# A change to a kernel

A Trainium2 kernel in raw Bass. Each change is traced through the code before it is run; then its result is given, and at the end why.

## The inputs

From the reference program:

~~~python
kernel_name = 'mk_gnn_preln_d2_gnn_r8_21e7b8'
~~~

The reference program's inputs, by name, type and shape:

~~~text
x: float32 [12500, 256]
src: int32 [200000]
dst: int32 [200000]
edge_weight: float32 [200000]
edge_weight1: float32 [200000, 1]
L0_gnn_weight: float32 [256, 256]
L1_gnn_Wq: float32 [256, 256]
L1_gnn_bq: float32 [256]
L1_gnn_Wk: float32 [256, 256]
L1_gnn_bk: float32 [256]
L1_gnn_Wv: float32 [256, 256]
L1_gnn_bv: float32 [256]
L1_gnn_Wo: float32 [256, 256]
L1_gnn_bo: float32 [256]
~~~

## The kernel

This version passes the check below. Parts that the changes do not touch are left out, as marked.

~~~python
from contextlib import ExitStack
import numpy as np
import concourse.bass as bass
from concourse import mybir
P = 128
N = 12500
E = 200000
D = 256
NH = 8
NB = 98
NLAST = N - (NB - 1) * P
T = 1563
J = T + NB - 1
# ... lines 14 to 25 stand in the diff
AX = mybir.AxisListType
class Engine:
    def __init__(self, sem):
        self.sem = sem
        self.count = 0
        self.todo = []
        self.seen = {}
    def waits(self, tokens):
        for t in tokens:
            if t is None:
                continue
            sem, value = t
            if self.seen.get(id(sem), 0) < value:
                self.seen[id(sem)] = value
                self.todo.append(lambda e, sem=sem, value=value: e.wait_ge(sem, value))
    def op(self, fn, *tokens):
        self.waits(tokens)
        self.count += 1
        sem = self.sem
        self.todo.append(lambda e: fn(e).then_inc(sem, 1))
        return (sem, self.count)
    def do(self, fn, *tokens):
        self.waits(tokens)
        self.todo.append(fn)
class Slot:
# ... lines 51 to 53 left out
    def dma(self, eng, fn, *tokens):
        eng.waits(tokens)
        self.count += 16
        sem = self.sem
        eng.todo.append(lambda e: fn(e).then_inc(sem, 16))
# ... lines 59 to 62 left out
def build(nc, x, src, dst, edge_weight, weight, Wq, bq, Wk, bk, Wv, bv, Wo, bo, out, dump=None):
    def dram(name, shape, dt=F32):
        return nc.dram_tensor(name, shape, dt, kind="Internal").ap()
    fields = dram("fields", (JP, 5 * P))
    starts = dram("starts", (JP, P))
    dvec = dram("dvec", (8, JP))
    ivec = dram("ivec", (8, JP), I32)
# ... lines 70 to 75 left out
    kvt = dram("kvt", (NB * P, KVW))
    qt = dram("qt", (NB * P, D))
    x1t = dram("x1t", (NB * P, D))
    with ExitStack() as top:
        top.enter_context(nc.allow_non_contiguous_dma(reason="vectors of one element per partition"))
        def mksem(name):
            return top.enter_context(nc.semaphore(name))
        def sb(stack, name, shape, dt=F32):
            return stack.enter_context(nc.sbuf_tensor(name, shape, dt))
        psum = [top.enter_context(nc.psum_tensor(f"ps{i}", [P, 512], F32)) for i in range(8)]
# ... lines 86 to 95 left out
        def phase(name, program, slots, kept=always):
            with ExitStack() as stack:
                eng = {k: Engine(mksem(f"{name}_{k}")) for k in ("pe", "dve", "act", "pool", "sp")}
                slot = {}
                used = [0, 0]
                for k, n in slots.items():
                    q = k in by_pool
                    while len(kept[q]) < used[q] + n:
                        kept[q].append(Slot(mksem(f"{name}_dma{int(q)}_{len(kept[q])}")))
                    slot[k] = kept[q][used[q]:used[q] + n]
                    used[q] += n
                program(stack, eng, slot)
                block = stack.enter_context(nc.Block())
                for key, deco in (("pe", block.tensor), ("dve", block.vector), ("act", block.scalar),
                                  ("pool", block.gpsimd), ("sp", block.sync)):
                    def run(e, todo=eng[key].todo):
                        for fn in todo:
                            fn(e)
                    deco(run)
        def four(kept, e, name):
            if "regs" not in kept:
                kept["regs"] = [e.alloc_register(f"{name}{i}") for i in range(4)]
            return kept["regs"]
        def bcast(ap, n):
            return ap.rearrange("p (a b) -> p a b", a=1).to_broadcast([P, n, ap.shape[-1]])
# ... lines 121 to 127 left out
        def histogram(stack, en, keyT, ready, name, more=None):
            pe, dve = en["pe"], en["dve"]
            hot = sb(stack, f"hot{name}", [P, 3, W, P], BF16)
            C = sb(stack, f"C{name}", [P, JP])
# ... lines 132 to 148 left out
            scan = None
            for k in range(4):
                n = min(512, T - 512 * k)
                first = scan is None
                scan = dve.op(lambda e, k=k, n=n, first=first: e.tensor_tensor_scan(
# ... lines 154 to 169 left out
        def ranks(stack, en, keyT, ready, name):
            dve = en["dve"]
            C, _, _, t_C = histogram(stack, en, keyT, ready, name)
# ... lines 173 to 180 left out
            def one(t):
# ... lines 182 to 184 left out
            def two(t):
# ... lines 186 to 226 left out
        def start(stack, en, sl):
# ... lines 228 to 232 left out
            ds = sb(stack, "ds", [P, 1])
# ... lines 234 to 236 left out
            t1 = dve.op(lambda e: e.tensor_scalar(ident[:, :], inti[:, :], 0.0, None, ALU.is_equal), a)
# ... lines 238 to 258 left out
            sp.waits([c.token for c in sl["cp"]])
        phase("start", start, {"cp": 3, "ld": 3})
        def sort_pass(k):
            def program(stack, en, sl):
# ... lines 263 to 300 left out
                done = [s.token for s in sl["sc"]]
# ... lines 302 to 313 left out
                sp.waits(done)
# ... lines 315 to 318 left out
        def prep(stack, en, sl):
# ... lines 320 to 380 left out
            for q in (pe, dve, act, pool, sp):
                q.waits([dt, t_fields, prev[0], prev[1]])
            first.close()
            crow = sb(stack, "crow", [P, 13, P])
            def stats():
# ... lines 386 to 391 left out
                for b in range(NB):
                    act.op(lambda e, b=b: e.activation(h[:, b, :], h[:, b, :], ACT.Relu, bias=sc[:, 2, b:b + 1],
                                                       scale=sc[:, 1, b:b + 1]), (dve.sem, dve.count))
# ... lines 395 to 405 left out
            sp.waits([dt, gen.token])
# ... lines 407 to 414 left out
        def l0a(stack, en, sl):
# ... lines 416 to 418 left out
            NT = 20
# ... lines 420 to 426 left out
            with ExitStack() as pre:
                tidx = sb(pre, "tidx", [P, 13], I32)
                bbc = sb(pre, "bbc", [P, JP])
                dl = sb(pre, "dl0", [P, JP])
                si = sb(pre, "si", [P, JP], I32)
                fg = sb(pre, "fg", [P, 2, 5 * P])
# ... lines 433 to 436 left out
                fgfree = [None] * 2
                psfree = [None] * 4
# ... lines 439 to 462 left out
                b4 = dve.op(lambda e: e.tensor_copy(si[:, :], sT[:, :]), psfree[2])
                b4 = dve.op(lambda e: e.tensor_scalar(si[:, :], si[:, :], 7, None, ALU.logical_shift_right), b4)
                b5 = dve.op(lambda e: e.tensor_copy(sdig[:, :], si[:, :]), b4)
            for q in (pe, dve, act, pool, sp):
                q.waits([b3, b5, *psfree, *fgfree, g])
            Ob = sb(stack, "Ob0", [P, 2, W, P], BF16)
            Os = sb(stack, "Os0", [P, 2, W, P], BF16)
            OT = sb(stack, "OT0", [P, NT, P])
# ... lines 471 to 482 left out
            tb = gen.dma(sp, lambda e: e.dma_start(basebc[:, :], bvec.to_broadcast([P, P])), g)
# ... lines 484 to 492 left out
            obtok, ostok, otok, hetok, hedone, rktok, scaled, ranked = ({} for _ in range(8))
# ... lines 494 to 497 left out
            def onehots(w):
                n = min(W, J - w * W)
                j0 = w * W
                obtok[w] = dve.op(lambda e: e.tensor_tensor(
                    Ob[:, w % 2, 0:n, :], bcast(iotab[:, :], n), rows_of(dloc[:, j0:j0 + n]), ALU.is_equal),
                    otok.get((j0 - W) // 4 - 1))
                ostok[w] = dve.op(lambda e: e.tensor_tensor(
                    Os[:, w % 2, 0:n, :], bcast(iotab[:, :], n), rows_of(sdig[:, j0:j0 + n]), ALU.is_equal),
                    ranked.get(j0 - W - 1))
            def columns(j):
                if j >= J:
                    return
                psb = psum[0][:, :].bitcast(BF16)
                w = j // W
                for i in range(4):
                    t = pe.op(lambda e, i=i: e.transpose(psb[:, i * P:(i + 1) * P], Ob[:, w % 2, j % W + i, :],
                                                         identb[:, :]), obtok[w], bank[0])
                bank[0] = otok[j // 4] = act.op(lambda e: e.copy(
                    OT[:, j % NT:j % NT + 4, :], psb[:, 0:4 * P].rearrange("p (j n) -> p j n", n=P)), t,
                    hedone.get(j - NT + 3))
            def products(j):
                if j % 4 == 0:
                    m = min(4, J - j)
                    def ld(e):
                        r = four(vals, e, "l0a")
                        e.load(r[:m], brow[0:1, j:j + m])
                        vals["v"] = [e.snap(x, min_val=0, max_val=NB - 1) for x in r[:m]]
# ... lines 525 to 532 left out
            def weigh(j):
                k = 1 + j % 3
                scaled[j] = bank[k] = act.op(lambda e: e.activation(mt[:, j % NM, 0:D], psum[k][:, 0:D], ACT.Copy,
                                                                    scale=wT[:, j:j + 1]),
# ... lines 537 to 541 left out
                if j % W == W - 1 or j == J - 1:
                    w = j // W
                    n = j % W + 1
                    j0 = w * W
# ... lines 546 to 565 left out
            pool.waits(mfree)
            sp.waits([dt, t_z])
        phase("l0a", l0a, {"gen": 1, "gen2": 1, "fg": 2, "cg": 2, "ms": 3 * W})
        hstack.close()
        def l0b(stack, en, sl):
            pe, dve, act, pool, sp = (en[k] for k in ("pe", "dve", "act", "pool", "sp"))
            (gen,) = sl["gen"]
            acc = sb(stack, "acc0", [P, NB, D])
# ... lines 574 to 590 left out
            O = sb(part, "O1", [P, 2, W, P])
# ... lines 592 to 611 left out
            ofree = [None] * 2
            vs, vd = {}, {}
            mtok, otok, ptok = {}, {}, {}
            S = {"acc": None}
            sp.waits([g])
            dve.waits([az, k])
            def load(w):
                for j in range(w * W, min(J, (w + 1) * W)):
                    if j % 4 == 0:
                        n = min(4, J - j)
                        def lds(e, j=j, n=n):
                            r = four(vs, e, "l0s")
                            e.load(r[:n], rows[0:1, 0, j:j + n])
                            vs["v"] = [e.snap(x, min_val=0, max_val=T - 1) for x in r[:n]]
                        sp.do(lds)
                    mtok[j] = sl["m"][j % NM].dma(sp, lambda e, j=j: e.dma_start(
                        mt[:, j % NM, :], msgs[bass.ds(vs["v"][j % 4] * P, P), :]), mfree[j % NM])
            def onehots(w):
                if w >= NW:
                    return
                j0 = w * W
                n = min(W, J - j0)
                s0 = j0 % NM
                a = dve.op(lambda e: e.tensor_tensor(sl8[:, w % 2, 0:n], mt[:, s0:s0 + n, D], bbc[:, j0:j0 + n],
                                                     ALU.subtract), *[mtok[j] for j in range(j0, j0 + n)])
                otok[w] = dve.op(lambda e: e.tensor_tensor(
                    O[:, w % 2, 0:n, :], bcast(iota[:, :], n), rows_of(sl8[:, w % 2, 0:n]), ALU.is_equal),
                    a, ofree[w % 2])
# ... lines 640 to 646 left out
            def add(j):
                if j % 4 == 0:
                    n = min(4, J - j)
                    def ld(e):
                        r = four(vd, e, "l0d")
                        e.load(r[:n], rows[0:1, 1, j:j + n])
                        vd["v"] = [e.snap(x, min_val=0, max_val=NB - 1) for x in r[:n]]
                    dve.do(ld)
                def fn(e):
                    t = acc[:, bass.ds(vd["v"][j % 4], 1), :].rearrange("p a b -> p (a b)")
                    return e.tensor_tensor(t, t, psum[j % 4][:, 0:D], ALU.add)
                S["acc"] = bank[j % 4] = dve.op(fn, ptok.pop(j), S["acc"])
# ... lines 659 to 669 left out
            for q in (pe, dve, act, pool, sp):
                q.waits([last, t_w, bt, *t_wt, *mfree])
# ... lines 672 to 687 left out
            def x_product(b):
                for f in range(2):
                    m[b] = pe.op(lambda e, f=f: e.matmul(psum[b % 4][:, 0:D], lhsT=acc[:, b, f * P:(f + 1) * P],
                                                         rhs=wts[:, f, :], start=(f == 0), stop=(f == 1)), bank[b % 4])
            def x_add(b):
                a[b] = bank[b % 4] = xfree[b % NX] = dve.op(lambda e: e.tensor_tensor(
                    acc[:, b, :], xt[:, b % NX, :], psum[b % 4][:, 0:D], ALU.add), m[b], l[b])
            def x_stats(b):
                sfree[b % 4] = dve.op(lambda e: e.bn_stats(stt[:, b % 4, :], acc[:, b, :]), a[b], sfree[b % 4])
                sl["st"][b % 4].dma(sp, lambda e: e.dma_start(x1t[b * P:(b + 1) * P, :], acc[:, b, :]), a[b],
# ... lines 698 to 700 left out
            pipeline([x_load, lambda b: None, lambda b: None, x_product, x_add, x_stats, x_aggr], NB)
            nrm = norm_all(dve, act, mv, sc, epst, *sfree, t_eps)
            NY = 3
# ... lines 704 to 706 left out
            kvo = sb(stack, "kvo", [P, NY, KVW])
# ... lines 708 to 712 left out
            ofree = [None] * NY
            def h_norm(b):
                s = b % NY
                hd[b] = act.op(lambda e: e.activation(ht[:, s, :], acc[:, b, :], ACT.Relu, bias=sc[:, 2, b:b + 1],
                                                      scale=sc[:, 1, b:b + 1]), nrm, hfree[s])
            def h_turn(b):
# ... lines 719 to 724 left out
                cp[b] = bank[k] = act.op(lambda e: e.copy(hT[:, b % NY, :], psum[k][:, 0:D]), tr[b], hTfree[b % NY])
# ... lines 726 to 737 left out
            def h_out(b):
                s = b % NY
                k, k2 = 2 + b % 2, 4 + b % 3
                a1 = bank[k] = dve.op(lambda e: e.tensor_tensor(qo[:, s, :], psum[k][:, 0:D], bias[:, 0, :], ALU.add),
                                      qm[b], ofree[s])
                dve.op(lambda e: e.tensor_tensor(kvo[:, s, 0:D], psum[k2][:, 0:D], bias[:, 1, :], ALU.add),
                       km[b], t_one)
                a3 = bank[k2] = dve.op(lambda e: e.tensor_tensor(
                    kvo[:, s, D:KVW].rearrange("p (h d) -> p h d", h=NH)[:, :, 0:32],
                    psum[k2][:, D:2 * D].rearrange("p (h d) -> p h d", h=NH),
                    bias[:, 2, :].rearrange("p (h d) -> p h d", h=NH), ALU.add))
                o = sl["qo"][s]
                o.dma(sp, lambda e: e.dma_start(qt[b * P:(b + 1) * P, :], qo[:, s, :]), a1)
                ofree[s] = o.dma(sp, lambda e: e.dma_start(kvt[b * P:(b + 1) * P, :], kvo[:, s, :]), a3)
            pipeline([h_norm, h_turn, h_products, h_out], NB)
            sp.waits(ofree + [q.token for q in sl["st"]])
        phase("l0b", l0b, {"gen": 1, "m": 3 * W, "w": 3, "x": 6, "st": 4, "qo": 3})
        def l1(stack, en, sl):
            pe, dve, act, pool, sp = (en[k] for k in ("pe", "dve", "act", "pool", "sp"))
            (gen,) = sl["gen"]
            acc = sb(stack, "acc2", [P, NB, NH, 33])
# ... lines 759 to 771 stand in the diff
                tidx = sb(pre, "tidx2", [P, 13], I32)
                same = sb(pre, "same", [P, JP + 1])
                tmp = sb(pre, "tmpI", [P, JP], I32)
                dl = sb(pre, "dl", [P, JP])
                fg = sb(pre, "fg2", [P, 2, 5 * P])
                g = gen.dma(sp, lambda e: e.dma_start(tidx[:, :], ivec[0:1, :].rearrange("a (c p) -> p (a c)", p=P)))
                g = gen.dma(sp, lambda e: e.dma_start(same[:, 1:JP + 1], dvec[3:4, :].to_broadcast([P, JP])))
                fgfree = [None] * 2
                psfree = [None] * 2
                for c in range(13):
                    s = c % 2
                    lf = sl["fg"][s].dma(pool, lambda e, c=c, s=s: e.indirect_dma_start(
                        fg[:, s, :], None, fields, bass.IndirectOffsetOnAxis(ap=tidx[:, c:c + 1], axis=0)),
                        g, fgfree[s])
                    for i, (dstt, k) in enumerate(((dl, 1), (sI, 0), (FT, 3), (LT, 4))):
                        a = pe.op(lambda e, i=i, s=s, k=k: e.transpose(psum[i % 2][:, 0:P],
                                                                       fg[:, s, k * P:(k + 1) * P], ident[:, :]),
                                  lf, psfree[i % 2])
# ... lines 790 to 798 stand in the diff
                    fgfree[s] = a
                a = dve.op(lambda e: e.scalar_tensor_tensor(
                    out=dloc[:, :], in0=same[:, 1:JP + 1], scalar=-float(P), in1=dl[:, :], op0=ALU.mult,
                    op1=ALU.add), psfree[0], psfree[1], g)
                m = dve.op(lambda e: e.memset(same[:, 0:1], -1.0), g)
                t = dve.op(lambda e: e.tensor_copy(tmp[:, :], same[:, 1:JP + 1]), g)
                r0 = dve.op(lambda e: e.tensor_copy(irow[0:1, :], tmp[0:1, :]), t)
# ... lines 806 to 822 stand in the diff
            PM = sb(stack, "PM", [64, P])
            PL = sb(stack, "PL", [P, W, 9])
            absent = sb(stack, "absent", [P, W])
            val = sb(stack, "val", [P, NH, W])
            D0 = sb(stack, "D0", [P, 2, NH, W])
# ... lines 828 to 837 stand in the diff
            dve.waits([az])
            kvfree = [None] * NK
            ofree = [None] * NOF
# ... lines 841 to 848 stand in the diff
            S = {"carry": t_carry, "d0": t_d0}
            def onehots(w):
                n = min(W, J - w * W)
                j0 = w * W
                obtok[w] = dve.op(lambda e: e.tensor_tensor(
                    Ob[:, w % 2, 0:n, :], bcast(iotab[:, :], n),
                    dloc[:, j0:j0 + n].rearrange("p (j a) -> p j a", a=1).to_broadcast([P, n, P]), ALU.is_equal),
                    obfree[w % 2])
            def columns(j):
                if j >= J:
                    return
                psb = psum[0][:, :].bitcast(BF16)
                w = j // W
                for i in range(4):
                    t = pe.op(lambda e, i=i: e.transpose(psb[:, i * P:(i + 1) * P], Ob[:, w % 2, j % W + i, :],
                                                         identb[:, :]), obtok[w], S.get("otp"))
                S["otp"] = otok[j // 4] = act.op(lambda e: e.copy(
                    OT[:, j % NT:j % NT + 4, :], psb[:, 0:4 * P].rearrange("p (j n) -> p j n", n=P)), t,
                    metok.get((j - NT) // W))
            def gather(j):
                if j < J:
                    kvtok[j] = sl["kv"][j % NK].dma(pool, lambda e: e.indirect_dma_start(
                        kv[:, j % NK, :], None, kvt, bass.IndirectOffsetOnAxis(ap=sI[:, j:j + 1], axis=0)),
                        kvfree[j % NK])
            def queries(j):
                if j >= J:
                    return
                if j % 4 == 0:
                    m = min(4, J - j)
                    def lds(e):
                        r = four(vs, e, "l1s")
                        e.load(r[:m], irow[0:1, j:j + m])
                        vs["b"] = [e.snap(x, min_val=0, max_val=NB - 1) for x in r[:m]]
                        r = four(vs.setdefault("B", {}), e, "l1t")
                        e.load(r[:m], irow[32:33, j:j + m])
                        vs["s"] = [e.snap(x, min_val=0, max_val=NQ - 1) for x in r[:m]]
                        r = four(vs.setdefault("C", {}), e, "l1u")
                        e.load(r[:m], irow[64:65, j:j + m])
                        vs["n"] = [e.snap(x, min_val=0, max_val=1) for x in r[:m]]
                    sp.do(lds)
                qtok[j] = sl["q"][j % NQ].dma(sp, lambda e: e.dma_start(
# ... lines 890 to 943 stand in the diff
                        act.waits([ofree[(j0 + i) % NOF]])
                        oftok[j0 + i] = None
                    o = act.op(lambda e, k=k, m=m: e.copy(Of[:, (j0 + k) % NOF:(j0 + k) % NOF + m, :],
                                                          Ob[:, w % 2, k:k + m, :]), obtok[w])
# ... lines 948 to 976 stand in the diff
                    ab = dve.op(lambda e: e.memset(val[:, :, :], 0.0), ab)
                yield
                v = dve.op(lambda e: e.tensor_tensor(
                    val[:, :, 0:n], v9[:, 0:n, 0:NH].rearrange("p j h -> p h j"), bcast(absent[:, 0:n], NH),
                    ALU.add), ab, S.get("scan"))
# ... lines 982 to 989 stand in the diff
                    val[:, :, :].rearrange("p a b -> p (a b)"), 0.0, ALU.add, ALU.max), v, d1)
                yield
                r = S["scan"] = dve.op(lambda e: e.tensor_tensor_scan(
                    ref[:, :, :].rearrange("p a b -> p (a b)")[:, ::-1],
# ... lines 994 to 1006 stand in the diff
                S["carry"] = dve.op(lambda e: e.tensor_copy(carry[:, :], ref[:, :, n - 1]), al)
# ... lines 1008 to 1086 stand in the diff
            wot = kv[:, 1:2, 0:2 * D].rearrange("p a (b d) -> p (a b) d", b=2)
            bias = kv[:, 2, 0:D]
            l = w[0].dma(sp, lambda e: e.dma_start(wraw, Wo.rearrange("(a p) d -> p a d", p=P)), *kvfree)
            bt = w[1].dma(sp, lambda e: e.dma_start(
                bias, bo.rearrange("(a d) -> a d", a=1).to_broadcast([P, D])))
            c = None
            for a in range(2):
                for b in range(2):
                    t = pe.op(lambda e, a=a, b=b: e.transpose(psum[0][:, 0:P], wraw[:, a, b * P:(b + 1) * P],
                                                              ident[:, :]), l, c, S["otp"])
                    c = act.op(lambda e, a=a, b=b: e.copy(wot[:, b, a * P:(a + 1) * P], psum[0][:, 0:P]), t,
                               *kvfree)
            t_wo = c
            rs = sI[:, 0:NB * NH].bitcast(F32).rearrange("p (b h) -> p b h", h=NH)
            a = dve.op(lambda e: e.tensor_scalar(rs, acc[:, :, :, 32], 1e-30, None, ALU.max), S_acc)
            t_rs = dve.op(lambda e: e.reciprocal(rs, rs), a)
# ... lines 1103 to 1109 stand in the diff
            ot = lambda b: kv[:, 3 + b % 3, 0:D]
            oT = lambda b: kv[:, 6 + b % 3, 0:D]
            xt = lambda b: kv[:, 9 + b % 6, 0:D]
            def o_load(b):
                l[b] = sl["x"][b % 6].dma(sp, lambda e: e.dma_start(xt(b), x1t[b * P:(b + 1) * P, :]), xf[b % 6])
            def o_scale(b):
                a[b] = dve.op(lambda e: e.tensor_tensor(
                    ot(b).rearrange("p (h d) -> p h d", h=NH), acc[:, b, :, 0:32],
                    rs[:, b, :].rearrange("p (h a) -> p h a", a=1).to_broadcast([P, NH, 32]), ALU.mult),
                    t_rs, otfr[b % 3])
            def o_turn(b):
# ... lines 1121 to 1124 left out
                c[b] = bank[k] = act.op(lambda e: e.copy(oT(b), psum[k][:, 0:D]), t[b], oTfr[b % 3])
            def o_product(b):
                k = UB[b % 3]
                for f in range(2):
                    m[b] = oTfr[b % 3] = pe.op(lambda e, f=f: e.matmul(
                        psum[k][:, 0:D], lhsT=oT(b)[:, f * P:(f + 1) * P], rhs=wot[:, f, :], start=(f == 0),
                        stop=(f == 1)), c[b], t_wo, bank[k])
                a2[b] = dve.op(lambda e: e.tensor_tensor(xt(b), xt(b), bias, ALU.add), l[b], bt)
            def o_out(b):
                k = UB[b % 3]
                n = P if b < NB - 1 else NLAST
                z = bank[k] = dve.op(lambda e: e.tensor_tensor(xt(b), xt(b), psum[k][:, 0:D], ALU.add), a2[b], m[b])
# ... lines 1137 to 1143 stand in the diff
    import numpy as _np
    import concourse.bacc as _bacc
    from concourse import mybir as _mybir
    from concourse.bass_utils import run_bass_kernel_spmd as _run
    nc = _bacc.Bacc("TRN2", target_bir_lowering=False, num_devices=1)
    arrays, args = {}, []
    for name in _INS:
        a = _np.ascontiguousarray(inputs[name])
        arrays[f"in_{name}"] = a
# ... lines 1153 to 1157 left out
~~~

## The check

Each version is built for the chip and then run in the instruction-level simulator with its race detector on. The run must end, and the outputs must be finite and agree with the reference within bounds. A version can fail by a data race, a semaphore race, a deadlock, NaN or inf, wrong values, a read of memory that it has not written, or a refusal by the build. The simulator fills memory that was never written with NaN and refuses most reads of bytes that still belong to an earlier tile.

## Change 1, to the kernel above

~~~diff
--- before.py
+++ after.py
@@ -14,12 +14,15 @@
 JP = 13 * P
 W = 8
 NW = -(-J // W)
+NQ2 = J // 2
+PERIOD = "XPAXPAXPAAXAXPOXAXAXPAXPXBPBBPBBB"
 KVW = 256 + NH * 33
 ROW = 257
 BIG = 1.0e30
 SCALE = float(np.float32(1.0) / np.sqrt(np.float32(32.0)))
 F32 = mybir.dt.float32
 I32 = mybir.dt.int32
+U8 = mybir.dt.uint8
 BF16 = mybir.dt.bfloat16
 ALU = mybir.AluOpType
 ACT = mybir.ActivationFunctionType
@@ -759,13 +762,13 @@
             irow = sb(stack, "irow", [P, JP], I32)
             sI = sb(stack, "sI", [P, JP], I32)
             dloc = sb(stack, "dloc2", [P, JP], BF16)
-            FT = sb(stack, "FT", [P, JP], BF16)
-            LT = sb(stack, "LT", [P, JP], BF16)
-            link = sb(stack, "link", [P, JP], BF16)
-            link0 = sb(stack, "link0", [P, NW])
-            NK = 20
+            FT = sb(stack, "FT", [P, JP], U8)
+            LT = sb(stack, "LT", [P, JP], U8)
+            link = sb(stack, "link", [P, JP], U8)
+            NK = 22
+            AHEAD = 6
             NQ = 4
-            NOF = 12
+            NOF = 16
             NT = 20
             az = pool.op(lambda e: e.memset(acc[:, :, :, :], 0.0))
             with ExitStack() as pre:
@@ -790,9 +793,6 @@
                         if k == 0:
                             psfree[i % 2] = dve.op(lambda e, i=i, c=c, dstt=dstt: e.tensor_scalar(
                                 dstt[:, c * P:(c + 1) * P], psum[i % 2][:, 0:P], float(N - 1), None, ALU.min), a)
-                        elif k == 3:
-                            psfree[i % 2] = act.op(lambda e, i=i, c=c, dstt=dstt: e.activation(
-                                dstt[:, c * P:(c + 1) * P], psum[i % 2][:, 0:P], ACT.Copy, scale=-BIG), a)
                         else:
                             psfree[i % 2] = act.op(lambda e, i=i, c=c, dstt=dstt: e.copy(
                                 dstt[:, c * P:(c + 1) * P], psum[i % 2][:, 0:P]), a)
@@ -806,17 +806,15 @@
                 r1 = dve.op(lambda e: e.tensor_scalar(irow[32:33, :], tmp[32:33, :], NQ - 1, None, ALU.bitwise_and), t)
                 a = dve.op(lambda e: e.tensor_tensor(dl[:, :], same[:, 1:JP + 1], same[:, 0:JP], ALU.not_equal), a, m)
                 r2 = dve.op(lambda e: e.tensor_copy(irow[64:65, :], dl[64:65, :]), a)
-                t1 = dve.op(lambda e: e.tensor_scalar(link[:, :], dl[:, :], -BIG, None, ALU.mult), a)
-                t_pre = dve.op(lambda e: e.tensor_scalar(
-                    link0[:, :], dl[:, :].rearrange("p (w i) -> p w i", i=W)[:, 0:NW, 0], -BIG, None, ALU.mult), a)
+                t1 = dve.op(lambda e: e.tensor_copy(link[:, :], dl[:, :]), a)
             for q in (pe, dve, act, pool, sp):
-                q.waits([r0, r1, r2, t1, t_pre, psfree[0], psfree[1], fgfree[0], fgfree[1]])
+                q.waits([r0, r1, r2, t1, psfree[0], psfree[1], fgfree[0], fgfree[1]])
             kv = sb(stack, "kv", [P, NK, KVW], F32)
             qb = sb(stack, "qb", [P, NQ, D])
             Ob = sb(stack, "Ob", [P, 2, W, P], BF16)
             Of = sb(stack, "Of", [P, NOF, P])
             OT = sb(stack, "OT2", [P, NT, P])
-            prod = sb(stack, "prod", [P, 2, D])
+            prod = sb(stack, "prod", [P, 2, 2, D])
             sims = sb(stack, "sims", [P, 2, NH, W])
             FB = sb(stack, "FB", [P, NH, W])
             FS = sb(stack, "FS", [64, P])
@@ -828,10 +826,11 @@
             fw = sb(stack, "fw", [P, NH, W])
             ref = sb(stack, "ref", [P, NH, W])
             carry = sb(stack, "carry", [P, NH])
+            cut = sb(stack, "cut", [P, 1])
             alpha = sb(stack, "alpha", [P, 2, NH])
             dd = sb(stack, "dd", [P, NH, W])
             pp = sb(stack, "pp", [P, 2, NH, W])
-            pv = sb(stack, "pv", [P, 2, NH * 33])
+            pv = sb(stack, "pv", [P, 4, NH * 33])
             t_carry = dve.op(lambda e: e.memset(carry[:, :], -BIG))
             t_d0 = act.op(lambda e: e.activation(D0[:, :, :, :].rearrange("p a b c -> p (a b c)"), iota[:, :],
                                                  ACT.Copy, scale=0.0, bias=-BIG))
@@ -841,8 +840,9 @@
             obfree = [None] * 2
             obtok, metok = {}, {}
             prodfree = [None] * 2
-            qefree = [None] * 3
-            ufree = [None] * 2
+            qefree = [None] * 2
+            ufree = [None] * 4
+            ufull = [None] * 4
             qdone = {}
             kvtok, qtok, otok, qetok, simtok, simfree, oftok = {}, {}, {}, {}, {}, {}, {}
             vs, vp, vd = {}, {}, {}
@@ -890,54 +890,60 @@
                     qb[:, bass.ds(vs["s"][j % 4], 1), :].rearrange("p a d -> p (a d)"),
                     qt[bass.ds(vs["b"][j % 4] * P, P), :], cond=vs["n"][j % 4],
                     bounds_check="skip_entire_dma"), qdone.get(j - NQ))
-            def expand(j):
-                if j >= J:
+            def expand(q):
+                if q >= NQ2:
                     return
-                if j % 4 == 0:
-                    m = min(4, J - j)
+                if q % 2 == 0:
                     def ldp(e):
                         r = four(vp, e, "l1p")
-                        e.load(r[:m], irow[32:33, j:j + m])
-                        vp["s"] = [e.snap(x, min_val=0, max_val=NQ - 1) for x in r[:m]]
+                        e.load(r[:4], irow[32:33, 2 * q:2 * q + 4])
+                        vp["s"] = [e.snap(x, min_val=0, max_val=NQ - 1) for x in r[:4]]
                     pe.do(ldp)
-                qetok[j] = qdone[j] = pe.op(lambda e: e.matmul(
-                    psum[1 + j % 3][:, 0:D], lhsT=OT[:, j % NT, :],
-                    rhs=qb[:, bass.ds(vp["s"][j % 4], 1), :].rearrange("p a d -> p (a d)"), start=True, stop=True),
-                    otok[j // 4], qtok[j], qefree[j % 3])
+                for j in (2 * q, 2 * q + 1):
+                    qetok[q] = qdone[j] = pe.op(lambda e, j=j: e.matmul(
+                        psum[1 + q % 2][:, j % 2 * D:j % 2 * D + D], lhsT=OT[:, j % NT, :],
+                        rhs=qb[:, bass.ds(vp["s"][j % 4], 1), :].rearrange("p a d -> p (a d)"), start=True,
+                        stop=True), otok[j // 4], qtok[j], qefree[q % 2])
             def scores(w):
                 n = min(W, J - w * W)
-                for i in range(n):
-                    j = w * W + i
-                    gather(j + 4)
-                    queries(j + 3)
-                    if i == 2 and w + 1 < NW:
-                        onehots(w + 1)
-                        columns(j + 6)
-                    if i == 5:
-                        columns(j + 7)
-                    expand(j + 2)
-                    pr = dve.op(lambda e, j=j: e.tensor_tensor(
-                        prod[:, j % 2, :], psum[1 + j % 3][:, 0:D],
-                        kv[:, j % NK, 0:D], ALU.mult), qetok.pop(j), kvtok[j], prodfree[j % 2])
-                    qefree[j % 3] = pr
+                for c in range(n // 2):
+                    q = w * W // 2 + c
+                    j = 2 * q
+                    for k in range(j + AHEAD, j + AHEAD + 2):
+                        gather(k)
+                    if c == 2 and w + 1 < NW:
+                        columns(w * W + W)
+                    if c == 3:
+                        columns(w * W + W + 4)
+                    expand(q + 1)
+                    queries(j + 6)
+                    queries(j + 7)
+                    s = j % NK
+                    pr = qefree[q % 2] = dve.op(lambda e: e.tensor_tensor(
+                        prod[:, q % 2, :, :], psum[1 + q % 2][:, :].rearrange("p (a d) -> p a d", a=2),
+                        kv[:, s:s + 2, 0:D], ALU.mult), qetok.pop(q), kvtok[j], kvtok[j + 1], prodfree[q % 2])
                     yield
-                    r = prodfree[j % 2] = dve.op(lambda e, j=j, w=w, i=i: e.tensor_reduce(
-                        sims[:, w % 2, :, i], prod[:, j % 2, :].rearrange("p (h d) -> p h d", h=NH), AX.X,
+                    r = prodfree[q % 2] = dve.op(lambda e: e.tensor_reduce(
+                        sims[:, w % 2, :, 2 * c:2 * c + 2].rearrange("p h i -> p i h"),
+                        prod[:, q % 2, :, :].rearrange("p a (h d) -> p a h d", h=NH), AX.X,
                         ALU.add), pr, simfree.get(w - 2))
-                    if n < W and i == n - 1:
-                        r = dve.op(lambda e, w=w, n=n: e.memset(sims[:, w % 2, :, n:W], 0.0), r)
+                    if n < W and c == n // 2 - 1:
+                        r = dve.op(lambda e: e.memset(sims[:, w % 2, :, n:W], 0.0), r)
                     simtok[w] = r
                     yield
             def softmax(w):
                 n = min(W, J - w * W)
                 j0 = w * W
-                fb = act.op(lambda e: e.copy(FB[:, :, :], bcast(FT[:, j0:j0 + W], NH)), S.get("tf"))
-                d1 = act.op(lambda e: e.copy(D0[:, 0, :, 1:W], bcast(link[:, j0 + 1:j0 + W], NH)), S.get("scan"),
-                            S["d0"])
-                d2 = act.op(lambda e: e.copy(D0[:, 1, :, 0:W - 1], bcast(link[:, j0 + 1:j0 + W], NH)))
-                tf = S["tf"] = pe.op(lambda e: e.transpose(psum[4][0:64, P:2 * P],
+                fb = act.op(lambda e: e.activation(FB[:, :, :], bcast(FT[:, j0:j0 + W], NH), ACT.Copy,
+                                                     scale=-BIG), S.get("tf"))
+                d1 = act.op(lambda e: e.activation(D0[:, 0, :, 1:W], bcast(link[:, j0 + 1:j0 + W], NH), ACT.Copy,
+                                                     scale=-BIG), S.get("scan"), S["d0"])
+                d2 = act.op(lambda e: e.activation(D0[:, 1, :, 0:W - 1], bcast(link[:, j0 + 1:j0 + W], NH),
+                                                     ACT.Copy, scale=-BIG))
+                d3 = act.op(lambda e: e.activation(cut[:, :], link[:, j0:j0 + 1], ACT.Copy, scale=-BIG), S.get("al"))
+                tf = S["tf"] = pe.op(lambda e: e.transpose(psum[3][0:64, P:2 * P],
                                                            FB[:, :, :].rearrange("p a b -> p (a b)"), ident[:, :]),
-                                     fb, S.get("b4"))
+                                     fb, S.get("d"))
                 for k in range(0, n, 4):
                     m = min(4, n - k)
                     for i in range(k, k + m):
@@ -948,29 +954,28 @@
                     for i in range(k, k + m):
                         oftok[j0 + i] = o
                 obfree[w % 2] = o
-                ts = pe.op(lambda e: e.transpose(psum[4][0:64, 0:P],
+                ts = pe.op(lambda e: e.transpose(psum[3][0:64, 0:P],
                                                  sims[:, w % 2, :, :].rearrange("p a b -> p (a b)"), ident[:, :]),
                            simtok[w])
-                fs = act.op(lambda e: e.copy(FS[:, :], psum[4][0:64, P:2 * P]), tf, ts, S.get("pm"))
+                fs = act.op(lambda e: e.copy(FS[:, :], psum[3][0:64, P:2 * P]), tf, ts, S.get("pm"))
                 yield
-                pm = S["pm"] = dve.op(lambda e: e.tensor_tensor_scan(PM[:, :], FS[:, :], psum[4][0:64, 0:P], 0.0,
+                pm = S["pm"] = dve.op(lambda e: e.tensor_tensor_scan(PM[:, :], FS[:, :], psum[3][0:64, 0:P], 0.0,
                                                                      ALU.add, ALU.max), fs, ts, S.get("tb"))
-                tb = S["tb"] = pe.op(lambda e: e.transpose(psum[4][:, 2 * P:2 * P + 64], PM[:, :],
+                tb = S["tb"] = pe.op(lambda e: e.transpose(psum[3][:, 2 * P:2 * P + 64], PM[:, :],
                                                            ident[0:64, 0:64]), pm)
                 l2 = act.op(lambda e: e.copy(PL[:, :, NH], LT[:, j0:j0 + W]), S.get("m9"))
                 yield
-                pl = S["b4"] = dve.op(lambda e: e.tensor_tensor(
+                pl = dve.op(lambda e: e.tensor_tensor(
                     PL[:, :, 0:NH].rearrange("p j h -> p h j"),
-                    psum[4][:, 2 * P:2 * P + 64].rearrange("p (h j) -> p h j", h=NH),
+                    psum[3][:, 2 * P:2 * P + 64].rearrange("p (h j) -> p h j", h=NH),
                     bcast(LT[:, j0:j0 + W], NH), ALU.mult), tb, S.get("m9"))
                 for i in range(n):
-                    m9 = pe.op(lambda e, i=i: e.matmul(psum[5][:, i * 9:(i + 1) * 9], lhsT=Of[:, (j0 + i) % NOF, :],
+                    m9 = pe.op(lambda e, i=i: e.matmul(psum[3][:, 320 + i * 9:320 + (i + 1) * 9], lhsT=Of[:, (j0 + i) % NOF, :],
                                                        rhs=PL[:, i, :], start=True, stop=True),
                                pl, l2, oftok[j0 + i], S.get("d"))
                 S["m9"] = m9
                 yield
-                yield
-                v9 = psum[5][:, 0:W * 9].rearrange("p (j k) -> p j k", k=9)
+                v9 = psum[3][:, 320:320 + W * 9].rearrange("p (j k) -> p j k", k=9)
                 ab = dve.op(lambda e: e.tensor_scalar(absent[:, 0:n], v9[:, 0:n, NH], BIG, -BIG, ALU.mult, ALU.add),
                             m9)
                 if n < W:
@@ -982,8 +987,8 @@
                 S["val"] = v
                 yield
                 v = dve.op(lambda e: e.scalar_tensor_tensor(
-                    out=val[:, :, 0], in0=carry[:, :], scalar=link0[:, w:w + 1], in1=val[:, :, 0], op0=ALU.add,
-                    op1=ALU.max), v, S["carry"])
+                    out=val[:, :, 0], in0=carry[:, :], scalar=cut[:, :], in1=val[:, :, 0], op0=ALU.add,
+                    op1=ALU.max), v, S["carry"], d3)
                 yield
                 f = dve.op(lambda e: e.tensor_tensor_scan(
                     fw[:, :, :].rearrange("p a b -> p (a b)"), D0[:, 0, :, :].rearrange("p a b -> p (a b)"),
@@ -994,13 +999,13 @@
                     D0[:, 1, :, :].rearrange("p a b -> p (a b)")[:, ::-1],
                     fw[:, :, :].rearrange("p a b -> p (a b)")[:, ::-1], 0.0, ALU.add, ALU.max), f, d2, S.get("me"))
                 for i in range(n):
-                    me = pe.op(lambda e, i=i: e.matmul(psum[5][:, 128 + i * NH:128 + (i + 1) * NH],
+                    me = pe.op(lambda e, i=i: e.matmul(psum[3][:, 392 + i * NH:392 + (i + 1) * NH],
                                                        lhsT=OT[:, (j0 + i) % NT, :], rhs=ref[:, :, i], start=True,
                                                        stop=True), r, S.get("d"))
                 metok[w] = S["me"] = me
                 yield
-                al = dve.op(lambda e: e.scalar_tensor_tensor(
-                    out=alpha[:, 0, :], in0=carry[:, :], scalar=link0[:, w:w + 1], in1=ref[:, :, 0], op0=ALU.add,
+                al = S["al"] = dve.op(lambda e: e.scalar_tensor_tensor(
+                    out=alpha[:, 0, :], in0=carry[:, :], scalar=cut[:, :], in1=ref[:, :, 0], op0=ALU.add,
                     op1=ALU.subtract), r, S.get("ex"))
                 ex = S["ex"] = act.op(lambda e: e.activation(alpha[:, 1, :], alpha[:, 0, :], ACT.Exp, scale=SCALE),
                                       al, S.get("resc"))
@@ -1008,79 +1013,105 @@
                 yield
                 d = S["d"] = simfree[w] = dve.op(lambda e: e.tensor_tensor(
                     dd[:, :, 0:n], sims[:, w % 2, :, 0:n],
-                    psum[5][:, 128:128 + n * NH].rearrange("p (j h) -> p h j", h=NH), ALU.subtract), me,
+                    psum[3][:, 392:392 + n * NH].rearrange("p (j h) -> p h j", h=NH), ALU.subtract), me,
                     S.get("pp"))
                 S["pp"] = act.op(lambda e: e.activation(pp[:, w % 2, :, 0:n], dd[:, :, 0:n], ACT.Exp, scale=SCALE),
-                                 d, S.get(f"ppf{w % 2}"))
-                yield
-                def rescale(e):
-                    r = four(vd, e, "l1d")
-                    e.load(r[:1], irow[0:1, j0:j0 + 1])
-                    b = e.snap(r[0], min_val=0, max_val=NB - 1)
-                    t = acc[:, bass.ds(b, 1), :, :].rearrange("p a h d -> p (a h) d")
-                    return e.tensor_tensor(t, t, alpha[:, 1, :].rearrange("p (h a) -> p h a", a=1)
-                                           .to_broadcast([P, NH, 33]), ALU.mult)
-                S["acc"] = S["resc"] = dve.op(rescale, ex, S.get("acc"))
+                                 d, S.get(f"ppf{w % 2}"), S.get(f"ppd{w % 2}"))
                 yield
             def sums(w):
                 n = min(W, J - w * W)
                 utok = {}
-                def weigh(i):
+                def load(i):
+                    def ld(e):
+                        r = four(vd, e, "l1d")
+                        e.load(r[:4], irow[0:1, w * W + i:w * W + i + 4])
+                        vd["v"] = [e.snap(x, min_val=0, max_val=NB - 1) for x in r[:4]]
+                    dve.do(ld)
+                def rescale(e):
+                    t = acc[:, bass.ds(vd["v"][0], 1), :, :].rearrange("p a h d -> p (a h) d")
+                    return e.tensor_tensor(t, t, alpha[:, 1, :].rearrange("p (h a) -> p h a", a=1)
+                                           .to_broadcast([P, NH, 33]), ALU.mult)
+                def weigh(c):
+                    i = 2 * c
                     j = w * W + i
-                    p = kvfree[j % NK] = dve.op(lambda e: e.tensor_tensor(
-                        pv[:, j % 2, :].rearrange("p (h d) -> p h d", h=NH),
-                        kv[:, j % NK, D:KVW].rearrange("p (h d) -> p h d", h=NH),
-                        pp[:, w % 2, :, i:i + 1].to_broadcast([P, NH, 33]), ALU.mult),
-                        S["pp"], S.get(f"pv{j % 2}"), kvtok.pop(j))
-                    utok[i] = S[f"pv{j % 2}"] = ofree[j % NOF] = pe.op(lambda e: e.matmul(
-                        psum[6 + j % 2][:, 0:NH * 33], lhsT=Of[:, j % NOF, :], rhs=pv[:, j % 2, :], start=True,
-                        stop=True), p, ufree[j % 2])
-                    S[f"ppf{w % 2}"] = p
+                    if c % 2 == 0:
+                        for k in range(2):
+                            p = kvfree[(j + k) % NK] = pool.op(lambda e, k=k: e.tensor_tensor(
+                                pv[:, (j + k) % 4, :].rearrange("p (h d) -> p h d", h=NH),
+                                kv[:, (j + k) % NK, D:KVW].rearrange("p (h d) -> p h d", h=NH),
+                                pp[:, w % 2, :, i + k:i + k + 1].to_broadcast([P, NH, 33]), ALU.mult),
+                                S["pp"], ufull[(j + k) % 4], kvtok.pop(j + k))
+                            sumup(i + k, p)
+                        S[f"ppf{w % 2}"] = p
+                    else:
+                        p = kvfree[j % NK] = kvfree[(j + 1) % NK] = dve.op(lambda e: e.tensor_tensor(
+                            pv[:, j % 4:j % 4 + 2, :].rearrange("p a (h d) -> p a h d", h=NH),
+                            kv[:, j % NK:j % NK + 2, D:KVW].rearrange("p a (h d) -> p a h d", h=NH),
+                            pp[:, w % 2, :, i:i + 2].rearrange("p h (a b) -> p a h b", b=1)
+                            .to_broadcast([P, 2, NH, 33]), ALU.mult),
+                            S["pp"], ufull[j % 4], ufull[(j + 1) % 4], kvtok.pop(j), kvtok.pop(j + 1))
+                        for k in range(2):
+                            sumup(i + k, p)
+                        S[f"ppd{w % 2}"] = p
+                def sumup(i, p):
+                    j = w * W + i
+                    utok[i] = ufull[j % 4] = ofree[j % NOF] = pe.op(lambda e: e.matmul(
+                        psum[4 + j % 4][:, 0:NH * 33], lhsT=Of[:, j % NOF, :], rhs=pv[:, j % 4, :], start=True,
+                        stop=True), p, ufree[j % 4])
                 def add(i):
                     j = w * W + i
-                    if i % 4 == 0:
-                        m = min(4, n - i)
-                        def ld(e):
-                            r = four(vd, e, "l1d")
-                            e.load(r[:m], irow[0:1, j:j + m])
-                            vd["v"] = [e.snap(x, min_val=0, max_val=NB - 1) for x in r[:m]]
-                        dve.do(ld)
+                    if i == 4:
+                        load(4)
                     def fn(e):
                         t = acc[:, bass.ds(vd["v"][i % 4], 1), :, :].rearrange("p a h d -> p (a h d)")
-                        return e.tensor_tensor(t, t, psum[6 + j % 2][:, 0:NH * 33], ALU.add)
-                    S["acc"] = ufree[j % 2] = dve.op(fn, utok.pop(i), S["acc"])
+                        return e.tensor_tensor(t, t, psum[4 + j % 4][:, 0:NH * 33], ALU.add)
+                    S["acc"] = ufree[j % 4] = dve.op(fn, utok.pop(i), S["acc"])
+                load(0)
+                S["acc"] = S["resc"] = dve.op(rescale, S["ex"], S.get("acc"))
                 weigh(0)
                 yield
-                for i in range(1, n):
-                    weigh(i)
+                weigh(1)
+                yield
+                for i in (0, 1):
+                    add(i)
                     yield
-                    add(i - 1)
+                if n > 4:
+                    weigh(2)
                     yield
-                add(n - 1)
-                yield
-            for j in range(4):
+                for i in (2, 3):
+                    add(i)
+                    yield
+                if n > 4:
+                    weigh(3)
+                    yield
+                    for i in range(4, n):
+                        add(i)
+                        yield
+            for j in range(AHEAD):
                 gather(j)
-            for j in range(3):
+            for j in range(6):
                 queries(j)
             onehots(0)
             columns(0)
             columns(4)
             expand(0)
-            expand(1)
-            for w in range(NW + 1):
-                one = scores(w) if w < NW else iter(())
-                two = softmax(w - 1) if w >= 1 else iter(())
-                three = sums(w - 1) if w >= 1 else iter(())
-                turns = 0
-                live = True
-                while live:
-                    live = next(one, 1) is None
-                    if next(two, 1) is None:
-                        live = True
+            done = iter(())
+            later = done
+            for w in range(NW + 2):
+                steps = {"P": scores(w) if w < NW else done, "X": softmax(w - 1) if 1 <= w <= NW else done,
+                         "A": later, "B": sums(w - 1) if 1 <= w <= NW else done}
+                for k in PERIOD:
+                    if k == "O":
+                        if w + 1 < NW:
+                            onehots(w + 1)
                     else:
-                        for _ in range(4):
-                            live = (next(three, 1) is None) or live
-                    turns += 1
+                        next(steps[k], None)
+                for k in "XP":
+                    assert next(steps[k], 1) == 1
+                for _ in steps["A"]:
+                    pass
+                later = steps["B"]
+            assert next(later, 1) == 1
             S_acc = S["acc"]
             w = sl["w"]
             wraw = kv[:, 0:1, 0:2 * D].rearrange("p a (b d) -> p (a b) d", b=2)
@@ -1103,7 +1134,7 @@
             for q in (dve, act, sp):
                 q.waits(kvfree)
             UB = (3, 6, 7)
-            pe.waits([*qefree, *ufree])
+            pe.waits([*qefree, *ufree, S["d"]])
             bank = {k: None for k in range(1, 8)}
             otfr, oTfr, xf = [None] * 3, [None] * 3, [None] * 6
             l, a, t, c, m, a2 = ({} for _ in range(6))
@@ -1137,7 +1168,7 @@
                 xf[b % 6] = sl["o"][b % 6].dma(sp, lambda e: e.dma_start(out[b * P:b * P + n, :], xt(b)[0:n, :]), z)
             pipeline([o_load, lambda b: None, o_scale, o_turn, o_product, o_out], NB)
             sp.waits(xf)
-        phase("l1", l1, {"gen": 1, "fg": 2, "kv": 20, "q": 4, "w": 2, "x": 6, "o": 6})
+        phase("l1", l1, {"gen": 1, "fg": 2, "kv": 22, "q": 4, "w": 2, "x": 6, "o": 6})
 _INS = ["x", "src", "dst", "edge_weight", "L0_gnn_weight", "L1_gnn_Wq", "L1_gnn_bq", "L1_gnn_Wk", "L1_gnn_bk",
         "L1_gnn_Wv", "L1_gnn_bv", "L1_gnn_Wo", "L1_gnn_bo"]
 def kernel(**inputs):
~~~

### Trace

1. The diff in order.
- Constants: NQ2 = J // 2, PERIOD and U8 are added.
- FT, LT and link go from BF16 to U8. link0 is removed, NK goes 20→22, NOF 12→16, and AHEAD = 6.
- The FT copy loses its -BIG scale, and link becomes a plain copy of dl.
- prod becomes [P,2,2,D], pv gets 4 slots, and cut [P,1] is new.
- qefree has 2 entries; ufree and ufull have 4.
- `expand` and `scores` work on tile pairs, in PSUM banks 1 and 2.
- `softmax` scales by -BIG on ScalarE, uses cut, and moves from banks 4 and 5 to bank 3.
- `sums` takes the rescale, weighs pairs on GpSimd or VectorE, and uses banks 4 to 7.
- The driver follows PERIOD. The tail waits also on S["d"], and the slots for "kv" are 22.

2. Numbers. J = 1563+97 = 1660, NW = 208, the last window has n = 4, and NQ2 = 830. 1660 is even, so pairs come out whole. NK = 22 is even, so `s = j % NK` with j even gives s+1 ≤ 21: `kv[:, s:s + 2, ...]` never passes the end.

3. FT, LT and link as U8: they hold 0/1, exact in a byte. ScalarE reads PSUM and writes FT and LT to SBUF, and VectorE copies link from dl there, so no narrow PSUM write occurs. The -BIG factor moves to `ACT.Copy, scale=-BIG` on reading. cut is written by d3, which waits for S["al"], its last reader of the window before; the first reader waits for d3. These meanings match the removed scaling.

4. PERIOD counts: X 10, P 8, A 8, B 6, O 1. `softmax` yields 10 times, so the following `next(steps[k], 1) == 1` holds. `scores` yields 2 per pair, 8 in a full window, so it also ends. `sums` yields 12 times: six in B, six in the next A, and the seventh A ends it. All A's precede the first B, so the older adds are queued before the next rescale.

5. Does vd["v"] survive? On VectorE the order is load(0), rescale, adds 0–3, load(4), adds 4–7, then the next window's load(0). Registers are read before being rewritten; ordering is by the one instruction list.

6. Bank 3. tf waits for S["d"], the last reader of the previous window. m9 waits for pl, and me waits for r, which follows ab and v. So PE writes and VectorE/ScalarE reads of this bank alternate through waits. Each product is a single start matmul; the Trainium skill's page on PSUM says `first_mm` clears bits and not data, so neighbouring columns survive.

7. `weigh` on GpSimd touches pv, kv and pp, all in SBUF; that is legal for that engine. `k=k` is bound; i and j are locals of one call. `sumup` likewise has one i and j per call. ufull guards pv, ufree guards banks 4–7.

8. Gathers: in window w, pair c, k = 8w+2c+6 reuses the slot of tile 8w+2c-16, in window w-2. Its weigh(3) comes at the second A, before the seventh P, which starts pair 3. The kvfree token therefore exists when read.

9. `queries(4)` in the prologue reads qdone.get(0), still None. The slot is the block number modulo 4 and the load is conditional on a block change. Whether the first six tiles hold five blocks depends on data not printed. This remains open and minor.

10. The pair loop of `scores`. Are the names in its lambdas fixed at the right time? `Engine.op` does `self.todo.append(lambda e: fn(e).then_inc(sem, 1))`, and `phase` calls fn only in `run`, after `program(stack, eng, slot)` has returned. So fn is evaluated after every generator has ended. The old code wrote `lambda e, j=j:` and `lambda e, j=j, w=w, i=i:`. The new code writes `dve.op(lambda e: e.tensor_tensor(prod[:, q % 2, :, :], psum[1 + q % 2]..., kv[:, s:s + 2, 0:D]` with q and s assigned inside `for c in range(n // 2)`. The wait tokens, by contrast, are evaluated at once.

11. Window 0 by hand. After the loop c = 3, q = 3, j = 6, s = 6. All four products are thus emitted as prod[:,1] = psum[2] × kv[:,6:8]. All four reductions write `sims[:, 0, :, 6:8]` from prod[:,1]. The waits belong to the intended pairs: the first takes qetok[0], kvtok[0] and kvtok[1].

12. The first product reads psum[2], bank 2. Its PE wait covers expand(0), the products of tiles 0 and 1 into bank 1. expand(1) is queued before it on PE and writes bank 2 with matmuls of tiles 2 and 3; on VectorE their completion value is first waited for by the second product. Those writes wait only for qefree[1] = None. Nothing orders PE's write and VectorE's read of bank 2. The PSUM page states that such a pair on one bank and quadrant is a collision.

13. The same product reads kv slots 6 and 7. gather(6) and gather(7) have just been queued on GpSimd, and their tokens kvtok[6], kvtok[7] are waited for only at c = 3. The read is unordered with both DMAs, and may meet bytes not yet written in kv. A DMA's data is known to have landed only after its full count of 16, so the waits on slots 0 and 1 do not help.

14. A middle window, w = 100: final q = 403, all products use bank 2 and the last pair's slots. Reductions touch columns 6:8, and no printed line fills columns 0:6 of sims. The transpose ts in softmax(0) reads all 64 columns, so unwritten data follows if the run goes on. In the last window (n = 4) final c = 1, q = 829, with the same pattern. The memset there uses n, constant per call, which is sound.

15. Other loops: `expand` binds j=j, and q is its argument. `gather` and `queries` are functions with their own j. In `softmax`, i, k and m are bound. Only the two VectorE lambdas of `scores` are late.

16. Weighing. Space: kv, Of, prod and pv grow by some 10 KiB against about 6 KiB freed; allocations left out prevent a total. The forecast is that the first product of window 0 breaks the order: VectorE reads bank 2 and kv slots 6–7 without their writers' waits. This is met before the unwritten sims columns reach the transpose. A data race comes first; an unwritten read is the close alternative, should the check on kv or sims fire earlier.

Verdict before the run: it fails with a data race (chance of passing: 4 in 100).

### Result

The version read memory that it had not written, or went out of bounds.

~~~text
RuntimeError: Attempt to read data for sbuf tensor kv (id: 131) accessed memory that's potentially conflicting with
  - tmpI (line 87, 
~~~

## Trying a fix

Step 13 found it: the late-bound VectorE product reads kv slots 6 and 7 before their gathers land, on bytes last held by tmpI; the message ends at "(line 87,". Bind q, s and c. Step 9's prologue also lets queries(4) and queries(5) raise semaphores that expand(0) awaits.

~~~diff
--- before.py
+++ after.py
@@ -920,9 +920,9 @@
                     queries(j + 7)
                     s = j % NK
-                    pr = qefree[q % 2] = dve.op(lambda e: e.tensor_tensor(
+                    pr = qefree[q % 2] = dve.op(lambda e, q=q, s=s: e.tensor_tensor(
                         prod[:, q % 2, :, :], psum[1 + q % 2][:, :].rearrange("p (a d) -> p a d", a=2),
                         kv[:, s:s + 2, 0:D], ALU.mult), qetok.pop(q), kvtok[j], kvtok[j + 1], prodfree[q % 2])
                     yield
-                    r = prodfree[q % 2] = dve.op(lambda e: e.tensor_reduce(
+                    r = prodfree[q % 2] = dve.op(lambda e, q=q, c=c: e.tensor_reduce(
                         sims[:, w % 2, :, 2 * c:2 * c + 2].rearrange("p h i -> p i h"),
                         prod[:, q % 2, :, :].rearrange("p a (h d) -> p a h d", h=NH), AX.X,
@@ -1090,5 +1090,5 @@
             for j in range(AHEAD):
                 gather(j)
-            for j in range(6):
+            for j in range(4):
                 queries(j)
             onehots(0)
@@ -1096,4 +1096,6 @@
             columns(4)
             expand(0)
+            for j in (4, 5):
+                queries(j)
             done = iter(())
             later = done
~~~

Each product and reduction now uses the pair whose tokens it awaits, and all eight sims columns are written. queries(4) and queries(5) find qdone[0] and qdone[1], so their increments follow the waits of expand(0), which needs only tiles 0 and 1; no cycle arises. No tile or semaphore is added. The remaining risk is a later fault in the GpSimd weighing, bank 3 or the tail that the early stop hid. Chance of passing: 84 in 100.

The patched version passed the check.

The run confirms that the four edits together satisfy the check; the patched version was not run on a chip. Binding `q`, `s` and `c` cures the fault and keeps the paired work. The prologue hunk was not tested alone, so the run does not prove it needed. With it, `queries(4)` and `queries(5)` wait for the products of `expand(0)`.

## Why change 1 failed

The deciding rule is that most reads of bytes which still belong to an earlier tile are refused; it comes from the stated check. A deferred lambda reads its free names when it is called, while its wait tokens are taken at once. Before the change, the defaults `j=j`, `w=w` and `i=i` kept the two together. A chip would be harmed too: by the code, wrong slots are multiplied and, in a full window, only `sims` columns 6 and 7 are filled (not run).

The trace in hindsight. Steps 10 to 14 reach the cause. Step 12 errs in one detail: the matmuls of `expand(1)` do not wait only for `qefree[1]`, but also for `otok[0]`, `qtok[2]` and `qtok[3]`. None of these orders them against the VectorE product, so its conclusion stands. Step 16 goes wrong with "A data race comes first". It assumed that the unordered accesses would be reported before the read itself was refused. Step 13 stopped at "may meet bytes not yet written" and never asked what those bytes held. `kv = sb(stack, "kv", ...)` follows the tiles of `pre`, so an earlier owner of its bytes was likely. The stated check refuses such a read while the bytes still belong to the earlier owner, and the message shows that here they still belonged to `tmpI`.

Step 9 calls its open point "minor" after looking only at the blocks. It missed the semaphores, which do not depend on the data: tiles 0 and 4 share `sl["q"][0]`, and tiles 1 and 5 share `sl["q"][1]`. With DMA increments of 16, as here, one that a wait did not count is safe only if ordered after the wait or after the increments that the wait counted. In the failing version `qdone.get(0)` and `qdone.get(1)` were still None, so no printed wait gave either order. The patched version supplies the first. No run shows whether the check would have reported this.

To carry over. When a loop body moves into deferred lambdas, check that every name in the operands that a later pass reassigns is fixed for its own pass, by a default or as a local of its own call, as in `weigh`. If a late value points at a slot not yet filled, work out whose bytes lie there before forecasting a race. When a prologue runs further ahead, check too that each increment that reuses a semaphore is ordered behind the wait on its earlier use, or behind the increments which that wait counted.
